# Limiting how many indirect gathers the Pool queue keeps outstanding, in the LSTM gate gather and the edge sender gather

A Trainium2 kernel in raw Bass, reviewed for correctness before it was run.

## The reference

~~~python
import numpy as np
import jax
import jax.numpy as jnp
def _softmax(x, axis=-1):
    return jax.nn.softmax(x, axis=axis)
def _gelu(x):
    return jax.nn.gelu(x, approximate=True)
def _silu(x):
    return jax.nn.silu(x)
def _sigmoid(x):
    return jax.nn.sigmoid(x)
def _layernorm(x, axis=-1, eps=1e-05):
    m = jnp.mean(x, axis=axis, keepdims=True)
    v = jnp.var(x, axis=axis, keepdims=True)
    return (x - m) / jnp.sqrt(v + eps)
def _scatter_add(tgt, idx, src, axis=0):
    return tgt.at[idx].add(src)
def _segment_sum(src, seg, n):
    return jax.ops.segment_sum(src, seg, n)
kernel_name = 'mk_gnn_resnorm_d2_gnn_r8_903ce2'
def setup_inputs(seed: int=0):
    np.random.seed(seed)
    _w = jnp.asarray
    def _rec_inputs():
        import jax
        import jax.numpy as jnp
        _gk = jax.random.key(seed)
        x = -0.000202 + 1 * jax.random.normal(jax.random.fold_in(_gk, 1), (6250, 128), jnp.float32)
        _s = jax.random.randint(jax.random.fold_in(_gk, 2), (50000,), 0, 6250, jnp.int32)
        _d = jax.random.randint(jax.random.fold_in(_gk, 3), (50000,), 0, 6250, jnp.int32)
        _loop = jnp.arange(6250, dtype=jnp.int32)
        src = jnp.concatenate([_s, _d, _loop])
        dst = jnp.concatenate([_d, _s, _loop])
        _o = jnp.argsort(dst, stable=True)
        src = src[_o]
        dst = dst[_o]
        edge_attr_4 = -0.000107899 + 1.00008 * jax.random.normal(jax.random.fold_in(_gk, 11), (106250, 4), jnp.float32)
        edge_attr_8 = jax.random.uniform(jax.random.fold_in(_gk, 12), (106250, 8), jnp.float32, 0.0, 1)
        return (x, src, dst, edge_attr_4, edge_attr_8)
    x, src, dst, edge_attr_4, edge_attr_8 = _rec_inputs()
    def _L0_gnn_setup():
        import jax, jax.numpy as jnp
        import numpy as np
        N = 6250
        DEG = 16
        DIM = 128
        H = 128
        def _lstm_last(seq, w_ih, w_hh, b):
            n = seq.shape[0]
            h_dim = w_hh.shape[1]
            h0 = jnp.zeros((n, h_dim), seq.dtype)
            def step(carry, x_t):
                h, c = carry
                gates = x_t @ w_ih.T + h @ w_hh.T + b
                i, f, g, o = jnp.split(gates, 4, axis=-1)
                c = jax.nn.sigmoid(f) * c + jax.nn.sigmoid(i) * jnp.tanh(g)
                h = jax.nn.sigmoid(o) * jnp.tanh(c)
                return ((h, c), None)
            (h, _), _ = jax.lax.scan(step, (h0, h0), jnp.swapaxes(seq, 0, 1))
            return h
        key = jax.random.key(seed)
        ks = jax.random.split(key, 8)
        x = jax.random.normal(ks[0], (N, DIM), dtype=jnp.float32)
        row = jnp.repeat(jnp.arange(N), DEG)
        col = jax.random.randint(ks[1], (N * DEG,), 0, N)
        edge_index = jnp.stack([row, col]).astype(jnp.int32)
        s = 1.0 / np.sqrt(H)
        w_ih = jax.random.uniform(ks[2], (4 * H, DIM), jnp.float32, -s, s)
        w_hh = jax.random.uniform(ks[3], (4 * H, H), jnp.float32, -s, s)
        b_ih = jax.random.uniform(ks[4], (4 * H,), jnp.float32, -s, s)
        b_hh = jax.random.uniform(ks[5], (4 * H,), jnp.float32, -s, s)
        w_lin = jax.random.uniform(ks[6], (H, H), jnp.float32, -s, s)
        b_lin = jax.random.uniform(ks[7], (H,), jnp.float32, -s, s)
        return {'x': x, 'edge_index': edge_index, 'w_ih': w_ih, 'w_hh': w_hh, 'b_ih': b_ih, 'b_hh': b_hh, 'w_lin': w_lin, 'b_lin': b_lin}
    _L0_gnn_all = _L0_gnn_setup()
    _L0_gnn_in = {k: v for k, v in _L0_gnn_all.items() if k in ('w_ih', 'w_hh', 'b_ih', 'b_hh', 'w_lin', 'b_lin')}
    del _L0_gnn_all
    def _L1_gnn_setup():
        import jax, jax.numpy as jnp
        import numpy as np
        MUL = 32
        N_NODES = 6250
        N_EDGES = 100000
        R3 = np.sqrt(3.0).astype(np.float32)
        key = jax.random.key(seed)
        ks = jax.random.split(key, 12)
        inp = {}
        inp['node_feats'] = jax.random.normal(ks[0], (N_NODES, 4 * MUL), dtype=jnp.float32)
        inp['edge_attrs'] = jax.random.normal(ks[1], (N_EDGES, 4), dtype=jnp.float32)
        inp['edge_feats'] = jax.random.uniform(ks[2], (N_EDGES, 8), dtype=jnp.float32)
        inp['edge_index'] = jax.random.randint(ks[3], (2, N_EDGES), 0, N_NODES)
        inp['W_up_s'] = jax.random.normal(ks[4], (MUL, MUL), dtype=jnp.float32)
        inp['W_up_v'] = jax.random.normal(ks[5], (MUL, MUL), dtype=jnp.float32)
        inp['A1'] = jax.random.normal(ks[6], (8, 64), dtype=jnp.float32) / np.sqrt(8.0)
        inp['b1'] = jnp.zeros((64,), dtype=jnp.float32)
        inp['A2'] = jax.random.normal(ks[7], (64, 64), dtype=jnp.float32) / np.sqrt(64.0)
        inp['b2'] = jnp.zeros((64,), dtype=jnp.float32)
        inp['A3'] = jax.random.normal(ks[8], (64, 4 * MUL), dtype=jnp.float32) * (10.0 * np.sqrt(6.0 / (64 + 4 * MUL)))
        inp['W_out_s'] = jax.random.normal(ks[9], (2 * MUL, MUL), dtype=jnp.float32)
        inp['W_out_v'] = jax.random.normal(ks[10], (2 * MUL, MUL), dtype=jnp.float32)
        return inp
    _L1_gnn_all = _L1_gnn_setup()
    _L1_gnn_in = {k: v for k, v in _L1_gnn_all.items() if k in ('W_up_s', 'W_up_v', 'A1', 'b1', 'A2', 'b2', 'A3', 'W_out_s', 'W_out_v')}
    del _L1_gnn_all
    return {'x': x, 'src': src, 'dst': dst, 'edge_attr_4': edge_attr_4, 'edge_attr_8': edge_attr_8, 'L0_gnn_w_ih': _L0_gnn_in['w_ih'], 'L0_gnn_w_hh': _L0_gnn_in['w_hh'], 'L0_gnn_b_ih': _L0_gnn_in['b_ih'], 'L0_gnn_b_hh': _L0_gnn_in['b_hh'], 'L0_gnn_w_lin': _L0_gnn_in['w_lin'], 'L0_gnn_b_lin': _L0_gnn_in['b_lin'], 'L1_gnn_W_up_s': _L1_gnn_in['W_up_s'], 'L1_gnn_W_up_v': _L1_gnn_in['W_up_v'], 'L1_gnn_A1': _L1_gnn_in['A1'], 'L1_gnn_b1': _L1_gnn_in['b1'], 'L1_gnn_A2': _L1_gnn_in['A2'], 'L1_gnn_b2': _L1_gnn_in['b2'], 'L1_gnn_A3': _L1_gnn_in['A3'], 'L1_gnn_W_out_s': _L1_gnn_in['W_out_s'], 'L1_gnn_W_out_v': _L1_gnn_in['W_out_v']}
def reference(x, src, dst, edge_attr_4, edge_attr_8, L0_gnn_w_ih, L0_gnn_w_hh, L0_gnn_b_ih, L0_gnn_b_hh, L0_gnn_w_lin, L0_gnn_b_lin, L1_gnn_W_up_s, L1_gnn_W_up_v, L1_gnn_A1, L1_gnn_b1, L1_gnn_A2, L1_gnn_b2, L1_gnn_A3, L1_gnn_W_out_s, L1_gnn_W_out_v):
    import jax
    import jax.numpy as jnp
    def _L0_gnn_ref(x, edge_index, w_ih, w_hh, b_ih, b_hh, w_lin, b_lin):
        import jax, jax.numpy as jnp
        import numpy as np
        N = 6250
        DEG = 16
        DIM = 128
        H = 128
        def _lstm_last(seq, w_ih, w_hh, b):
            n = seq.shape[0]
            h_dim = w_hh.shape[1]
            h0 = jnp.zeros((n, h_dim), seq.dtype)
            def step(carry, x_t):
                h, c = carry
                gates = x_t @ w_ih.T + h @ w_hh.T + b
                i, f, g, o = jnp.split(gates, 4, axis=-1)
                c = jax.nn.sigmoid(f) * c + jax.nn.sigmoid(i) * jnp.tanh(g)
                h = jax.nn.sigmoid(o) * jnp.tanh(c)
                return ((h, c), None)
            (h, _), _ = jax.lax.scan(step, (h0, h0), jnp.swapaxes(seq, 0, 1))
            return h
        n, d = x.shape
        deg = edge_index.shape[1] // n
        col = edge_index[1]
        seq = x[col].reshape(n, deg, d)
        h_last = _lstm_last(seq, w_ih, w_hh, b_ih + b_hh)
        return h_last @ w_lin.T + b_lin
    def _L1_gnn_ref(node_feats, edge_attrs, edge_feats, W_up_s, W_up_v, A1, b1, A2, b2, A3, W_out_s, W_out_v, edge_index):
        import jax, jax.numpy as jnp
        import numpy as np
        MUL = 32
        N_NODES = 6250
        N_EDGES = 100000
        R3 = np.sqrt(3.0).astype(np.float32)
        num_nodes = node_feats.shape[0]
        sender, receiver = (edge_index[0], edge_index[1])
        s = node_feats[:, :MUL]
        v = node_feats[:, MUL:].reshape(num_nodes, MUL, 3)
        inv = 1.0 / np.sqrt(MUL).astype(np.float32)
        s = s @ W_up_s * inv
        v = jnp.einsum('nui,uw->nwi', v, W_up_v) * inv
        h = jax.nn.silu(edge_feats @ A1 + b1)
        h = jax.nn.silu(h @ A2 + b2)
        tpw = h @ A3
        w0, w1, w2, w3 = jnp.split(tpw, 4, axis=1)
        ss = s[sender]
        vs = v[sender]
        y_s = edge_attrs[:, :1]
        y_v = edge_attrs[:, 1:4]
        out_s0 = ss * y_s * w0
        out_s3 = jnp.einsum('eui,ei->eu', vs, y_v) / R3 * w3
        out_v1 = ss[:, :, None] * y_v[:, None, :] * w1[:, :, None]
        out_v2 = vs * y_s[:, :, None] * w2[:, :, None]
        E = ss.shape[0]
        mji = jnp.concatenate([out_s0, out_s3, out_v1.reshape(E, 3 * MUL), out_v2.reshape(E, 3 * MUL)], axis=1)
        message = jax.ops.segment_sum(mji, receiver, num_segments=num_nodes) / 10.0
        ms = message[:, :2 * MUL]
        mv = message[:, 2 * MUL:].reshape(num_nodes, 2 * MUL, 3)
        inv2 = 1.0 / np.sqrt(2 * MUL).astype(np.float32)
        out_s = ms @ W_out_s * inv2
        out_v = jnp.einsum('nui,uw->nwi', mv, W_out_v) * inv2
        return jnp.concatenate([out_s, out_v.reshape(num_nodes, 3 * MUL)], axis=1)
    edge_index = jnp.stack([src, dst])
    x = _layernorm(x + _L0_gnn_ref(x, edge_index, L0_gnn_w_ih, L0_gnn_w_hh, L0_gnn_b_ih, L0_gnn_b_hh, L0_gnn_w_lin, L0_gnn_b_lin), axis=-1)
    x = _layernorm(x + _L1_gnn_ref(x, edge_attr_4, edge_attr_8, L1_gnn_W_up_s, L1_gnn_W_up_v, L1_gnn_A1, L1_gnn_b1, L1_gnn_A2, L1_gnn_b2, L1_gnn_A3, L1_gnn_W_out_s, L1_gnn_W_out_v, edge_index), axis=-1)
    return x
_drawn_inputs = setup_inputs
def setup_inputs(seed=0):
    import zlib
    import numpy as np
    out = dict(_drawn_inputs(seed))
    spreads = {'L1_gnn_b1': (0.0, 0.1), 'L1_gnn_b2': (0.0, 0.1)}
    factors = {'L0_gnn_b_ih': 4.056, 'L0_gnn_b_hh': 4.669}
    for name, (base, spread) in spreads.items():
        noise = np.random.default_rng([zlib.crc32(name.encode()), seed]).standard_normal(out[name].shape)
        drawn = base * np.exp(spread * noise) if base else spread * noise
        out[name] = jnp.asarray(drawn.astype(out[name].dtype))
    for name, factor in factors.items():
        out[name] = (out[name] * factor).astype(out[name].dtype)
    return out
~~~

## The kernel before

This version passed the check below.

Parts that the change does not touch are left out, as marked.

~~~python
from contextlib import ExitStack
import numpy as np
import concourse.bass as bass
from concourse import mybir
F32 = mybir.dt.float32
F32R = mybir.dt.float32r
I32 = mybir.dt.int32
BF16 = mybir.dt.bfloat16
ALU = mybir.AluOpType
ACT = mybir.ActivationFunctionType
P = 128
NODES, DIM, HID = 6250, 128, 128
EDGES = 106250
STEPS = EDGES // NODES
MUL = 32
NODE_TILES = -(-NODES // P)
NODE_COLS = NODE_TILES * P
LAST_ROWS = NODES - (NODE_TILES - 1) * P
CHUNK = 512
CHUNKS = [(c, min(CHUNK, NODE_COLS - c)) for c in range(0, NODE_COLS, CHUNK)]
NCH = len(CHUNKS)
FOURS = [range(n, min(n + 4, NODE_TILES)) for n in range(0, NODE_TILES, 4)]
WORK = [(t, c) for t in range(STEPS) for c in range(NCH)]
GATES = (0, 2, 1, 3)
SLOTS = 5
GROUP = 8
HALF = GROUP // 2
SUPER = 64
EDGE_TILES = -(-(-(-EDGES // P)) // SUPER) * SUPER
NGROUP = EDGE_TILES // GROUP
NHALF = 2 * NGROUP
QUAD = 64
ROUNDS = NODE_TILES
TURN = NODE_COLS
FAR = 1 << 24
MSG = 2 * P
RING = 4
def window_starts():
    centre = (np.arange(EDGE_TILES) + 0.5) * P * NODES / EDGES
    return np.clip(np.rint((centre - P / 2) / QUAD), 0, (TURN - P) // QUAD).astype(int)
START = window_starts()
WINDOWS = [np.flatnonzero(START == g) for g in np.unique(START)]
NWIN = len(WINDOWS)
FIRST = {int(w[0]): i for i, w in enumerate(WINDOWS)}
LAST = {int(w[-1]): i for i, w in enumerate(WINDOWS)}
WINDOW_OF = {int(tile): i for i, w in enumerate(WINDOWS) for tile in w}
def build(nc, t):
    ctx = ExitStack()
    with ctx:
        def sb(name, shape, dt=F32, scope=ctx):
            return scope.enter_context(nc.sbuf_tensor(name, shape, dt))
        def ps(name, shape, dt=F32, scope=ctx):
            return scope.enter_context(nc.psum_tensor(name, shape, dt))
        def sem(name):
            return ctx.enter_context(nc.semaphore(name))
        x1 = sb("x1", [P, NODE_TILES, DIM])
        dst = sb("dst", [P, EDGE_TILES])
        rel = sb("rel", [P, EDGE_TILES])
        base_row = sb("base_row", [P, EDGE_TILES])
        base_turn = sb("base_turn", [P, EDGE_TILES])
        iota = sb("iota", [P, P])
        src_index = sb("src_index", [P, EDGE_TILES], I32)
        attr = sb("attr", [P, 4, EDGE_TILES])
        ones = sb("ones", [P, P])
        ident = sb("ident", [P, P])
        eps = sb("eps", [P, 1])
        w_up = sb("w_up", [P, P])
        a1 = sb("a1", [P, GROUP * P])
        a2 = sb("a2", [P, P])
        a3 = sb("a3", [P, P])
        b12 = sb("b12", [P, 2])
        w_out = sb("w_out", [P, MSG])
        w_lin = sb("w_lin", [P, P])
        b_lin = sb("b_lin", [P, 1])
        rounds_word = sb("rounds_word", [1, 1], I32)
        stats = sb("stats", [P, NODE_TILES, 6])
        moments = sb("moments", [P, NODE_TILES, 2])
        rstd = sb("rstd", [P, NODE_TILES])
        slot_cols = 4 * 4 * HID
        pool_cols = SLOTS * slot_cols + 2 * CHUNK
        shared = sb("shared", [P, NODE_COLS + pool_cols])
        acc = shared[:, 0:NODE_TILES * MSG].rearrange("p (n f) -> p n f", f=MSG)
        banks = [ps(f"bank{i}", [P, 512]) for i in range(8)]
        s_const = sem("s_const")
        s_wait = [sem(f"s_gather{i}") for i in range(SLOTS)]
        def flat_view(tile):
            return tile[:].rearrange("p a n -> p (a n)")
        def flat(tile, slot):
            return tile[:, slot].rearrange("p a n -> p (a n)")
        def root(act_e, c, s_mom, s_sqrt):
            tiles = slice(FOURS[c][0], FOURS[c][-1] + 1)
            act_e.wait_ge(s_mom, c + 1)
            act_e.activation(rstd[:, tiles], moments[:, tiles, 1], ACT.Sqrt, bias=eps[:]).then_inc(s_sqrt, 1)
        def normalise(dve, residual, s_sum, s_st, s_mom, s_sqrt, s_rstd, s_norm):
            def moments_of(c):
                dve.wait_ge(s_st, c + 1)
                for n in FOURS[c]:
                    last = dve.bn_aggr(moments[:, n, :], stats[:, n, :])
                last.then_inc(s_mom, 1)
            def invert(c):
                tiles = slice(FOURS[c][0], FOURS[c][-1] + 1)
                dve.wait_ge(s_sqrt, c + 1)
                dve.reciprocal(rstd[:, tiles], rstd[:, tiles]).then_inc(s_rstd, 1)
            def stats_of(c):
                dve.wait_ge(s_sum, c + 1)
                for n in FOURS[c]:
                    last = dve.bn_stats(stats[:, n, :], x1[:, n, :])
                last.then_inc(s_st, 1)
            def scale_rows(c):
                dve.wait_ge(s_rstd, c + 1)
                for n in FOURS[c]:
# ... lines 112 to 126 left out
        with ExitStack() as scope:
            cell = shared[:, 0:NODE_COLS]
            pool_of = shared[:, NODE_COLS:NODE_COLS + pool_cols]
            rows = pool_of[:, 0:SLOTS * slot_cols].rearrange("p (s j n) -> p s j n", s=SLOTS, j=4)
            candidate = pool_of[:, SLOTS * slot_cols:pool_cols].rearrange("p (s n) -> p s n", s=2)
            x_t = cell
            in_rows = pool_of[:, 0:8 * CHUNK].rearrange("p (s n) -> p s n", s=8)
# ... lines 134 to 137 left out
            not_below = flat_view(lin_t)[:, 0:EDGE_TILES]
            count = sb("count", [P, 1], scope=scope)
            missed = sb("missed", [1, 1], scope=scope)
            bias2 = sb("bias2", [P, 8], scope=scope)
# ... lines 142 to 169 left out
            with nc.Block() as block:
                @block.sync
                def _(sp):
# ... lines 173 to 177 left out
                    sp.dma_start(base_turn[:], t["base_turn"]).then_inc(s_const, 16)
                    for tile, name in ((w_hh, "w_hh"), (w_lin[:], "w_lin"), (ident[:], "ident"),
                                       (seq_index[:], "seq_index"), (bias2[:], "bias2")):
                        sp.dma_start(tile, t[name]).then_inc(s_idx, 16)
                    for n in range(NODE_TILES):
                        sp.wait_ge(s_row[n % 2], n // 2 + 1)
# ... lines 184 to 192 left out
                def _(pe):
# ... lines 194 to 204 left out
                    pe.wait_ge(s_row[1], NODE_TILES // 2)
                    pe.wait_ge(s_prep, 5)
                    pe.matmul(banks[7][0:1, 0:1], count[:], ones[:, 0:1], start=True, stop=True).then_inc(s_count, 1)
                @block.scalar
                def _(act_e):
                    def high(i):
                        act_e.wait_ge(s_xt[i], 16)
                        act_e.activation(h_hi[:, part_cols(i)], x_t[:, part_cols(i)], ACT.Copy).then_inc(s_hi_x, 1)
                    high(0)
                    high(1)
                    for i, part in enumerate(parts):
                        for n in map(int, part):
                            if n % 2:
                                copy_row(act_e, n, lambda out, bank: act_e.activation(out, bank, ACT.Copy))
                            if n == part[0] and i + 2 < len(parts):
                                high(i + 2)
                @block.vector
                def _(dve):
                    def low(i):
                        dve.wait_ge(s_hi_x, i + 1)
                        dve.tensor_tensor(h_lo[:, part_cols(i)], x_t[:, part_cols(i)],
                                          h_hi[:, part_cols(i)].bitcast(F32), ALU.subtract).then_inc(s_lo_x, 1)
                    dve.wait_ge(s_wts, 16)
                    dve.tensor_copy(w_hi[:], w_ih).then_inc(s_split, 1)
                    dve.wait_ge(s_split, 1)
                    dve.tensor_tensor(w_lo[:], w_ih, w_hi[:].bitcast(F32), ALU.subtract).then_inc(s_lo_x, 1)
                    low(0)
                    low(1)
                    def as_number():
                        dve.wait_ge(s_const, 48)
                        dve.tensor_copy(dst[:], dst_int).then_inc(s_prep, 1)
                    def relative():
                        dve.wait_ge(s_prep, 1)
                        dve.tensor_tensor(rel[:], dst[:], base_row[:], ALU.subtract).then_inc(s_prep, 1)
                    def not_before():
                        dve.wait_ge(s_prep, 2)
                        dve.tensor_scalar(not_below, rel[:], 0.0, None, ALU.is_ge).then_inc(s_prep, 1)
                    def not_after():
                        dve.wait_ge(s_prep, 3)
                        dve.scalar_tensor_tensor(inside, rel[:], float(P), not_below, ALU.is_lt,
                                                 ALU.mult).then_inc(s_prep, 1)
                    def per_partition():
                        dve.wait_ge(s_prep, 4)
                        dve.tensor_reduce(count[:], inside, mybir.AxisListType.X, ALU.add).then_inc(s_prep, 1)
                    def high_weights():
                        dve.wait_ge(s_idx, 16 * 5)
                        dve.tensor_tensor(bias2[:, 0:4], bias2[:, 0:4], bias2[:, 4:8], ALU.add)
                        dve.tensor_copy(lin_hi[:], w_lin[:]).then_inc(s_split, 1)
                    def low_weights():
                        dve.wait_ge(s_split, 2)
                        dve.tensor_tensor(lin_lo[:], w_lin[:], lin_hi[:].bitcast(F32), ALU.subtract)
                    besides = [as_number, relative, not_before, not_after, per_partition, high_weights, low_weights]
                    for i, part in enumerate(parts):
                        for n in map(int, part):
                            if n % 2 == 0:
                                copy_row(dve, n, dve.tensor_copy)
                                if n >= NODE_TILES // 4 and besides:
                                    besides.pop(0)()
                            if n == part[0] + 1 and i + 2 < len(parts):
                                low(i + 2)
                    for step in besides:
                        step()
                    dve.wait_ge(s_count, 1)
                    dve.tensor_scalar(missed[:], banks[7][0:1, 0:1], float(EDGES), float(ROUNDS - 1),
                                      ALU.is_lt, ALU.mult).then_inc(s_prep, 1)
                    dve.wait_ge(s_prep, 6)
                    dve.tensor_scalar(rounds_word[:], missed[:], 1.0, None, ALU.add).then_inc(s_prep, 1)
                    dve.wait_ge(s_prep, 7)
            with nc.Block() as block:
                @block.sync
                def _(sp):
                    small = [(tile[:], t[name]) for tile, name in (
                        (src_index, "src"), (w_up, "w_up"), (a1, "a1"), (a2, "a2"),
                        (a3, "a3"), (b12, "b12"), (w_out, "w_out"), (b_lin, "b_lin"), (iota, "iota"))]
                    large = [(x1[:, tiles[0]:tiles[-1] + 1, :].rearrange("p a d -> p (a d)"),
                              t["x_nodes"][:, tiles[0] * DIM:(tiles[-1] + 1) * DIM]) for tiles in FOURS]
                    large += [(attr[:, k, :], t["attr4"][:, k * EDGE_TILES:(k + 1) * EDGE_TILES]) for k in range(4)]
                    loads = small + large
                    for i, (tile, source) in enumerate(loads):
                        sp.wait_ge(s_act, 8 * (i + 1))
                        sp.dma_start(tile, source).then_inc(s_rest, 16)
                    sp.wait_ge(s_rest, 16 * len(loads))
                @block.gpsimd
                def _(pool):
                    pool.wait_ge(s_idx, 64)
                    for k, (step, c) in enumerate(WORK):
                        if SLOTS <= k < NCH + SLOTS:
                            pool.wait_ge(s_gate, 4 * (k - SLOTS + 1))
                        elif k >= SLOTS:
                            pool.wait_ge(s_turned, k - SLOTS + 1 - NCH)
                        c0, width = CHUNKS[c]
                        for j in range(width // P):
                            col = (c0 // P + j) * STEPS + step
                            pool.indirect_dma_start(
                                out=rows[:, k % SLOTS, j, :], out_offset=None, in_=t["gates"],
                                in_offset=bass.IndirectOffsetOnAxis(ap=seq_index[:, col:col + 1], axis=0),
                            ).then_inc(s_wait[k % SLOTS], 16)
                @block.tensor
                def _(pe):
                    def turn_gate(k, q):
                        step, c = WORK[k]
                        bank, cols = banks[4 * (k % 2) + q], slice(GATES[q] * HID, (GATES[q] + 1) * HID)
                        if k >= 2 and q == 0:
                            if k - 2 < NCH:
                                pe.wait_ge(s_cell, k - 1)
                            else:
                                pe.wait_ge(s_ig, k - 1 - NCH)
                        if k >= 2 and q == 2:
                            if k - 2 < NCH:
                                pe.wait_ge(s_act, 4 * (k - 2) + 3)
                            else:
                                pe.wait_ge(s_cell, k - 1)
                        if k >= 2 and q == 3:
                            pe.wait_ge(s_hidden, k - 1)
                        for j in range(CHUNKS[c][1] // P):
                            last = pe.matmul(bank[:, j * P:(j + 1) * P], rows[:, k % SLOTS, j, cols], ident[:],
                                             is_transpose=True, start=(j == 0), stop=False,
                                             skip_group_check=True)
                        if step == 0:
                            last.then_inc(s_gate, 1)
                        elif q == 3:
                            last.then_inc(s_turned, 1)
                    def from_hidden(k, q):
                        c0, width = CHUNKS[WORK[k][1]]
                        bank, cols = banks[4 * (k % 2) + q], slice(GATES[q] * HID, (GATES[q] + 1) * HID)
                        for w, h in ((w_lo, h_hi), (w_hi, h_lo), (w_hi, h_hi)):
                            last = pe.matmul(bank[:, 0:width], w[:, cols], h[:, c0:c0 + width],
                                             start=False, stop=(w is w_hi and h is h_hi),
                                             skip_group_check=True)
                        last.then_inc(s_gate, 1)
                    landed = [0] * SLOTS
                    pe.wait_ge(s_idx, 64)
                    for k, (step, c) in enumerate(WORK):
                        c0, width = CHUNKS[c]
                        landed[k % SLOTS] += 16 * (width // P)
                        pe.wait_ge(s_wait[k % SLOTS], landed[k % SLOTS])
                        turn_gate(k, 0)
                        turn_gate(k, 1)
                        turn_gate(k, 2)
                        if step:
                            pe.wait_ge(s_hidden, k - NCH + 1)
                            from_hidden(k, 0)
                            from_hidden(k, 1)
                            from_hidden(k, 2)
                        turn_gate(k, 3)
                        if step:
                            from_hidden(k, 3)
                @block.scalar
                def _(act_e):
                    def tanh_cell(k):
                        c0, width = CHUNKS[WORK[k][1]]
                        act_e.wait_ge(s_cell, k + 1)
                        if k >= 2:
                            act_e.wait_ge(s_new, k - 1)
                        act_e.activation(tanh_c[:, k % 2, 0:width], cell[:, c0:c0 + width],
                                         ACT.Tanh).then_inc(s_tanh, 1)
                    for k, (step, c) in enumerate(WORK):
                        width = CHUNKS[c][1]
                        for q, gate in enumerate(GATES):
                            n = 4 * k + q
                            if q == 2 and k:
                                tanh_cell(k - 1)
                            values = banks[n % 8][:, 0:width]
                            act_e.wait_ge(s_gate, n + 1)
                            act_e.activation(candidate[:, k % 2, 0:width] if gate == 2 else values, values,
                                             ACT.Tanh if gate == 2 else ACT.Sigmoid,
                                             bias=bias2[:, gate:gate + 1]).then_inc(s_act, 1)
                    tanh_cell(len(WORK) - 1)
                @block.vector
                def _(dve):
                    def hidden_product(k):
                        out = banks[4 * (k % 2) + 3][:, 0:CHUNKS[WORK[k][1]][1]]
                        dve.wait_ge(s_tanh, k + 1)
                        dve.tensor_tensor(out, out, tanh_c[:, k % 2, 0:CHUNKS[WORK[k][1]][1]], ALU.mult).then_inc(s_new, 1)
                    def hidden_hi(k):
                        c0, width = CHUNKS[WORK[k][1]]
                        dve.wait_ge(s_new, k + 1)
                        dve.tensor_copy(h_hi[:, c0:c0 + width], banks[4 * (k % 2) + 3][:, 0:width]).then_inc(s_hi, 1)
                    def hidden_lo(k):
# ... lines 384 to 430 left out
            with nc.Block() as block:
# ... lines 432 to 436 left out
                def _(pe):
# ... lines 438 to 445 left out
                    def turn_back(c):
# ... lines 447 to 452 left out
                        last.then_inc(s_back, 1)
                    def turn(c):
                        pe.wait_ge(s_norm, c + 1)
                        if c >= 2:
# ... lines 457 to 468 left out
                    for c in range(len(FOURS) + 5):
# ... lines 470 to 473 left out
                        if 4 <= c < len(FOURS) + 4:
                            turn(c - 4)
                        if 5 <= c:
                            project(c - 5)
                @block.vector
                def _(dve):
                    def residual(c):
                        tiles = FOURS[c]
                        here = x1[:, tiles[0]:tiles[-1] + 1, :]
                        dve.wait_ge(s_back, c + 1)
                        dve.tensor_tensor(here, here, banks[6 + c % 2][:, 0:P * len(tiles)].rearrange(
                            "p (a d) -> p a d", d=P), ALU.add).then_inc(s_sum, 1)
                    normalise(dve, residual, s_sum, s_st, s_mom, s_sqrt, s_rstd, s_norm)
                @block.scalar
                def _(act_e):
                    def copy_linear(c):
                        width = P * len(FOURS[c])
                        act_e.wait_ge(s_po, c + 1)
                        if c >= 2:
                            act_e.wait_ge(s_back, c - 1)
                        act_e.activation(lin_t[:, c % 2, 0:width], banks[c % 2][:, 0:width], ACT.Identity,
                                         bias=b_lin[:]).then_inc(s_lin, 1)
                    def copy_turned(c):
                        width = P * len(FOURS[c])
                        act_e.wait_ge(s_x1t, c + 1)
                        if c >= 2:
                            act_e.wait_ge(s_upp, c - 1)
                        act_e.activation(flat(x1t, c % 2)[:, 0:width], banks[2 + c % 2][:, 0:width],
                                         ACT.Copy).then_inc(s_x1c, 1)
                    def copy_projected(c):
                        width = P * len(FOURS[c])
                        act_e.wait_ge(s_upp, c + 1)
                        if c >= 2:
                            act_e.wait_ge(s_table[c % 2], 16 * (c // 2))
                        act_e.activation(flat(up, c % 2)[:, 0:width], banks[4 + c % 2][:, 0:width], ACT.Copy,
                                         scale=float(1 / np.sqrt(np.float32(MUL)))).then_inc(s_up, 1)
                    for c in range(len(FOURS) + 5):
                        if c < len(FOURS):
                            copy_linear(c)
                        if 2 <= c < len(FOURS) + 2:
                            root(act_e, c - 2, s_mom, s_sqrt)
                        if 4 <= c < len(FOURS) + 4:
                            copy_turned(c - 4)
                        if 5 <= c:
                            copy_projected(c - 5)
                @block.sync
                def _(sp):
                    for c, tiles in enumerate(FOURS):
                        sp.wait_ge(s_up, c + 1)
                        sp.dma_start(t["table"][tiles[0] * P:(tiles[-1] + 1) * P, :].rearrange("(a p) d -> p a d", p=P),
                                     up[:, c % 2, 0:len(tiles), :]).then_inc(s_table[c % 2], 16)
                    for i in range(2):
                        sp.wait_ge(s_table[i], 16 * len(range(i, len(FOURS), 2)))
        feats = sb("feats", [P, 2, 512])
        h1 = sb("h1", [P, 2, 512])
        h2 = sb("h2", [P, 2, 512])
        sender = sb("sender", [P, 4, HALF, P])
        msg = sb("msg", [P, RING, HALF, 8, MUL])
        side = sb("side", [P, 2, HALF, 3, MUL])
        select = sb("select", [P, RING, HALF, P])
        wrap = sb("wrap", [P, EDGE_TILES])
        e_rel, e_turn = sem("e_rel"), sem("e_turn")
        e_feats = [sem("e_feats0"), sem("e_feats1")]
        e_gather = [sem(f"e_gather{i}") for i in range(4)]
        e_p1, e_h1, e_p2, e_h2, e_w, e_scaled = (sem(n) for n in ("e_p1", "e_h1", "e_p2", "e_h2", "e_w", "e_scaled"))
        e_sel, e_msg, e_half, e_acc = (sem(n) for n in ("e_sel", "e_msg", "e_half", "e_acc"))
        e_side, e_free, e_next = (sem(n) for n in ("e_side", "e_free", "e_next"))
        e_sems = [e_rel, e_turn, *e_feats, *e_gather, e_p1, e_h1, e_p2, e_h2, e_w, e_scaled,
                  e_sel, e_msg, e_half, e_acc, e_side, e_free, e_next]
        mlp_bank, weight_bank, scaled_bank, acc_bank = banks[0], banks[1:3], banks[3:5], banks[5:7]
        slot_bank = banks[7][:, 0:P].rearrange("p (j n) -> p j n", j=1)
        rounds = nc.values_load(rounds_word[0:1, 0:1], min_val=1, max_val=ROUNDS)
        with nc.Fori(0, rounds):
            with nc.Block() as block:
                @block.sync
                def _(sp):
                    for s in range(EDGE_TILES // SUPER):
                        if s >= 2:
                            sp.wait_ge(e_p1, GROUP * (s - 1))
                        sp.dma_start(feats[:, s % 2, :], t["attr8"][s]).then_inc(e_feats[s % 2], 16)
                @block.gpsimd
                def _(pool):
                    for hg in range(NHALF):
                        if hg >= 4:
                            pool.wait_ge(e_msg, hg - 3)
                        for j in range(HALF):
                            tile = hg * HALF + j
                            pool.indirect_dma_start(
                                out=sender[:, hg % 4, j, :], out_offset=None, in_=t["table"],
                                in_offset=bass.IndirectOffsetOnAxis(ap=src_index[:, tile:tile + 1], axis=0),
                            ).then_inc(e_gather[hg % 4], 16)
                @block.tensor
                def _(pe):
                    def mlp1(g):
                        if g >= NGROUP:
                            return
                        s, b = divmod(g, SUPER // GROUP)
                        if b == 0:
                            pe.wait_ge(e_feats[s % 2], 16 * (s // 2 + 1))
                        if g:
                            pe.wait_ge(e_h2, g)
                        pe.matmul(mlp_bank[:], a1[:, b * P:(b + 1) * P], feats[:, s % 2, :],
                                  start=True, stop=True).then_inc(e_p1, 1)
                    def mlp2(g):
                        if g >= NGROUP:
                            return
                        pe.wait_ge(e_h1, g + 1)
                        pe.matmul(mlp_bank[:], a2[:], h1[:, g % 2, :], start=True, stop=True).then_inc(e_p2, 1)
                    def mlp3(hg):
                        if hg >= NHALF:
                            return
                        g, half = divmod(hg, 2)
                        if half == 0:
                            pe.wait_ge(e_h2, g + 1)
                        if hg >= 2:
                            pe.wait_ge(e_scaled, 2 * (hg - 1))
                        for j in range(HALF):
                            channels = slice(64 * half, 64 * half + 64)
                            last = pe.matmul(weight_bank[hg % 2][:, j * P:(j + 1) * P],
                                             h2[channels, g % 2, j * P:(j + 1) * P],
                                             a3[channels, :], start=True, stop=True)
                        last.then_inc(e_w, 1)
                    def sum_receivers(hg):
                        if hg < 0:
                            return
                        pe.wait_ge(e_sel, hg + 1)
                        pe.wait_ge(e_msg, hg + 1)
                        for j in range(HALF):
                            tile = hg * HALF + j
                            i = WINDOW_OF[tile]
                            if tile in FIRST and i >= 2:
                                pe.wait_ge(e_acc, i - 1)
                            last = pe.matmul(acc_bank[i % 2][:, 0:MSG], select[:, hg % RING, j, :],
                                             msg[:, hg % RING, j].rearrange("p k u -> p (k u)"),
                                             start=(tile in FIRST), stop=(tile in LAST))
                        last.then_inc(e_half, 1)
                    for g in range(2):
                        mlp1(g)
                        mlp2(g)
                        mlp3(g)
                    for g in range(NGROUP):
                        mlp1(g + 2)
                        mlp3(2 * g + 2)
                        sum_receivers(2 * g - 1)
                        mlp2(g + 2)
                        mlp3(2 * g + 3)
                        sum_receivers(2 * g)
                    sum_receivers(NHALF - 1)
                @block.scalar
                def _(act_e):
                    def silu1(g):
                        if g >= NGROUP:
                            return
                        act_e.wait_ge(e_p1, g + 1)
                        if g >= 2:
                            act_e.wait_ge(e_p2, g - 1)
                        act_e.activation(h1[:, g % 2, :], mlp_bank[:], ACT.Silu, bias=b12[:, 0:1]).then_inc(e_h1, 1)
                    def silu2(g):
                        if g >= NGROUP:
                            return
                        act_e.wait_ge(e_p2, g + 1)
                        if g >= 2:
                            act_e.wait_ge(e_w, 2 * (g - 1))
                        act_e.activation(h2[:, g % 2, :], mlp_bank[:], ACT.Silu, bias=b12[:, 1:2]).then_inc(e_h2, 1)
                    def by_attributes(pair):
                        hg, i = divmod(pair, 2)
                        w = weight_bank[hg % 2][:].rearrange("p (j v r u) -> p j v r u", j=HALF, v=2, r=2)
                        wy = scaled_bank[i][:].rearrange("p (j v k u) -> p j v k u", j=2, v=2, k=4)
                        act_e.wait_ge(e_w, hg + 1)
                        if pair >= 2:
                            act_e.wait_ge(e_free, pair - 1)
                        for j in range(2):
                            tile = hg * HALF + 2 * i + j
                            for k in range(4):
                                last = act_e.activation(wy[:, j, :, k, :], w[:, 2 * i + j, :, min(k, 1), :], ACT.Copy,
                                                        scale=attr[:, k, tile:tile + 1])
                        last.then_inc(e_scaled, 1)
                    for g in range(2):
# ... lines 652 to 661 left out
                def _(dve):
                    dve.tensor_copy(slot_bank[:, 0], iota[:]).then_inc(e_rel, 1)
                    dve.wait_ge(e_rel, 1)
                    def selections(hg):
                        if hg >= NHALF:
                            return
                        if hg >= RING:
                            dve.wait_ge(e_half, hg - RING + 1)
                        dve.tensor_tensor(select[:, hg % RING], slot_bank.to_broadcast([P, HALF, P]),
                                          rel[:, hg * HALF:(hg + 1) * HALF].rearrange("p (j n) -> p j n", n=1)
                                          .to_broadcast([P, HALF, P]), ALU.is_equal).then_inc(e_sel, 1)
                    def products(pair):
                        hg, i = divmod(pair, 2)
                        tiles = slice(2 * i, 2 * i + 2)
                        m, along = msg[:, hg % RING, tiles], side[:, hg % 2, tiles]
# ... lines 677 to 684 left out
                    def messages(hg):
                        dve.wait_ge(e_gather[hg % 4], 16 * HALF * (hg // 4 + 1))
                        products(2 * hg)
                        products(2 * hg + 1)
# ... lines 689 to 691 left out
                    def add_window(i):
                        start = QUAD * int(START[WINDOWS[i][0]])
                        block, turn = divmod(start, P)
                        dve.wait_ge(e_half, int(WINDOWS[i][-1]) // HALF + 1)
                        if i:
                            dve.wait_ge(e_acc, i)
                        pieces = {0: [(0, P, 0)], 64: [(64, P, 0), (0, 64, 1)]}[turn]
                        for low, high, after in pieces:
                            here = acc[low:high, block + after, :]
# ... lines 701 to 704 left out
                    for hg in range(NHALF):
                        messages(hg)
                        selections(hg + 1)
                        while done < NWIN and WINDOWS[done][-1] < (hg - 1) * HALF:
                            add_window(done)
                            done += 1
# ... lines 711 to 724 left out
            with nc.Block() as block:
                @block.gpsimd
                def _(pool):
                    with pool.If(rounds > 1):
# ... lines 729 to 748 left out
                        pool.wait_ge(e_next, 11)
                        pool.dma_reset(range(e_gather[0].num, e_gather[3].num + 1))
                        for s in e_sems:
                            pool.sem_clear(s)
# ... lines 753 to 756 left out
        with nc.Block() as block:
            @block.tensor
            def _(pe):
                def turn(c):
                    if c >= 2:
                        pe.wait_ge(f_low, c - 1)
# ... lines 763 to 768 left out
                def project(c):
# ... lines 770 to 777 left out
                    last.then_inc(f_po, 1)
                turn(0)
                pe.wait_ge(f_w, 1)
                for c in range(len(FOURS)):
                    if c + 1 < len(FOURS):
                        turn(c + 1)
                    project(c)
            @block.vector
# ... lines 786 to 829 left out
def lay_out(i):
# ... lines 831 to 841 left out
    a["attr8"] = (np.pad(i["edge_attr_8"], ((0, epad), (0, 0)))
                  .reshape(EDGE_TILES // SUPER, SUPER // GROUP, 2, HALF, P, 8)
                  .transpose(0, 1, 2, 5, 3, 4).reshape(EDGE_TILES // SUPER, P, HALF * P))
    a["w_ih"] = i["L0_gnn_w_ih"].T
    a["w_hh"] = i["L0_gnn_w_hh"].T
# ... lines 847 to 881 left out
def kernel(**inputs):
# ... lines 883 to 886 left out
    t = {k: nc.dram_tensor(k + "_in", v.shape, mybir.dt.from_np(v.dtype), kind="ExternalInput").ap()
         for k, v in arrays.items()}
    t["table"] = nc.dram_tensor("table", (NODE_COLS, P), F32, kind="Internal").ap()
    t["gates"] = nc.dram_tensor("gates", (NODE_COLS, 4 * HID), F32, kind="Internal").ap()
    t["turned"] = nc.dram_tensor("turned", (P, NODE_TILES * MSG), F32, kind="Internal").ap()
    t["out"] = nc.dram_tensor("out", (NODES, DIM), F32, kind="ExternalOutput").ap()
# ... lines 893 to 896 left out
~~~

## The change

The change bounds how far the Pool engine runs ahead with its row gathers. In the LSTM phase each `indirect_dma_start` from `t["gates"]` first waits for the gather issued `LEAD` = 3 places earlier. In the edge phase each gather from `t["table"]` waits for the one two tiles earlier. Both limits reuse the completion semaphores that the consumers already wait on, `s_wait[slot]` and `e_gather[rank]`, with a target computed from how many gathers each has carried.

~~~diff
--- before.py
+++ after.py
@@ -22,8 +22,9 @@
 FOURS = [range(n, min(n + 4, NODE_TILES)) for n in range(0, NODE_TILES, 4)]
 WORK = [(t, c) for t in range(STEPS) for c in range(NCH)]
 GATES = (0, 2, 1, 3)
 SLOTS = 5
+LEAD = 3
 GROUP = 8
 HALF = GROUP // 2
 SUPER = 64
 EDGE_TILES = -(-(-(-EDGES // P)) // SUPER) * SUPER
@@ -286,16 +287,21 @@
                     sp.wait_ge(s_rest, 16 * len(loads))
                 @block.gpsimd
                 def _(pool):
                     pool.wait_ge(s_idx, 64)
+                    begun = []
                     for k, (step, c) in enumerate(WORK):
                         if SLOTS <= k < NCH + SLOTS:
                             pool.wait_ge(s_gate, 4 * (k - SLOTS + 1))
                         elif k >= SLOTS:
                             pool.wait_ge(s_turned, k - SLOTS + 1 - NCH)
                         c0, width = CHUNKS[c]
                         for j in range(width // P):
                             col = (c0 // P + j) * STEPS + step
+                            if len(begun) >= LEAD:
+                                slot = begun[-LEAD]
+                                pool.wait_ge(s_wait[slot], 16 * begun[:len(begun) - LEAD + 1].count(slot))
+                            begun.append(k % SLOTS)
                             pool.indirect_dma_start(
                                 out=rows[:, k % SLOTS, j, :], out_offset=None, in_=t["gates"],
                                 in_offset=bass.IndirectOffsetOnAxis(ap=seq_index[:, col:col + 1], axis=0),
                             ).then_inc(s_wait[k % SLOTS], 16)
@@ -557,8 +563,11 @@
                         if hg >= 4:
                             pool.wait_ge(e_msg, hg - 3)
                         for j in range(HALF):
                             tile = hg * HALF + j
+                            if tile >= 2:
+                                turn, rank = divmod((tile - 2) // HALF, 4)
+                                pool.wait_ge(e_gather[rank], 16 * (HALF * turn + (tile - 2) % HALF + 1))
                             pool.indirect_dma_start(
                                 out=sender[:, hg % 4, j, :], out_offset=None, in_=t["table"],
                                 in_offset=bass.IndirectOffsetOnAxis(ap=src_index[:, tile:tile + 1], axis=0),
                             ).then_inc(e_gather[hg % 4], 16)
~~~

## The check

The check is the build for the chip, then a run in the instruction-level simulator with its race detector on. The run must end, and the outputs must be finite and agree with the reference within bounds. The ways it can end:

A. it passes
B. a data race: two accesses to the same memory (SBUF, PSUM or DRAM) that nothing orders, a PSUM bank conflict among them
C. a semaphore race: a wait that different increments can meet, or an increment or clear that is not ordered with a wait and can change what the wait sees
D. deadlock or hang: instructions wait on each other for ever, whether the build finds the cycle, the simulator stops, or the run times out
E. NaN or inf turns up in an output or on the way
F. wrong values: finite, but they differ from the reference by more than the check allows
G. a read of memory that was never written or still holds another tile's data, or an access out of bounds
H. the build refuses the kernel: no space, an operand or instruction that the hardware rules do not allow, or a check of the builder such as low-precision accumulation
I. the chip stops the program with an error

## The review, before the run

**Semaphore targets under the new waits (most risk).** Before the change, every visible wait on `s_wait` or `e_gather` asked for the total of all increments issued on that semaphore so far. PE waits for `landed[k % SLOTS]`, which grows by `16 * (width // P)`, so all four gathers of a chunk are covered. DVE waits for `16 * HALF * (hg // 4 + 1)`, again all four. With such totals, only one set of increments can meet the wait.

The new waits stop part-way through a group. Take the LSTM gather at k = 0. Gathers j = 0, 1, 2 are issued with no wait between them, and each adds 16 to `s_wait[0]`. Before j = 3, `begun` is `[0, 0, 0]`, so `slot` is 0, the count over `begun[:1]` is 1, and Pool waits for `s_wait[0] >= 16`. Up to 48 may be arriving at that moment from three unordered DMAs. The value 16 can come from j = 0, from j = 1 or j = 2, or from a mix of their per-engine increments.

In the steady state with full chunks:
- j = 0 waits for gather 1 of the previous chunk while gathers 2 and 3 are outstanding on the same semaphore.
- j = 1 waits for gather 2 while gather 3 is outstanding.
- j = 2 waits for gather 3, a full total and unambiguous.
- j = 3 waits for gather 0 of its own chunk while 1 and 2 are outstanding.

The edge phase has the same shape. Tile 2 waits for `e_gather[0] >= 16` while tiles 0 and 1 have both been issued on `e_gather[0]`. Tile 3 waits for 32 while tile 2 can also add 16.

The Trainium skill's "DMA: Bandwidth & Descriptors" says a partial target on a semaphore shared by in-flight DMAs can be filled by the later one, and that one queue does not order completions. Its remedy is one semaphore per in-flight slot. The older code keeps to this with `e_feats[s % 2]` and `s_table[c % 2]`.

**Effect on data.** No consumer relies on the new waits. `rows` reuse is still held by `s_gate` and `s_turned`, `sender` reuse by `e_msg`, and readers by the full totals. An early release would loosen the limit without corrupting a value. So the exposure is the race detector's judgement of the wait itself.

**Counts.** `begun[:len(begun) - LEAD + 1]` ends at the awaited gather, so the count is right, including the last chunk of width 128 with a single gather. In the edge phase, `divmod((tile - 2) // HALF, 4)` gives the turn and the rank, and `HALF * turn + (tile - 2) % HALF + 1` is the correct ordinal. No target exceeds what was already issued.

**Deadlock.** Each new wait names a DMA that Pool has already issued and that needs nothing further from Pool. No cycle arises with PE, DVE or ACT.

**Repeated rounds.** `e_gather` is in `e_sems`, and the clears follow `pool.wait_ge(e_next, 11)` on Pool. The new waits sit earlier on that same engine, so the clears do not overtake them.

**Build and scope.** The local names `turn` and `rank` stay inside the Pool function. No tile, shape, dtype or access pattern changed, so space, uninitialised reads and numerics stand as before.

**Least trusted place.** `pool.wait_ge(s_wait[slot], 16 * begun[:len(begun) - LEAD + 1].count(slot))`, first at k = 0, j = 3. It would be accepted only if the detector treats DMAs on one Pool queue as completing in order.

Chances: A 0.34, B 0.02, C 0.58, D 0.03, E 0.003, F 0.01, G 0.005, H 0.01, I 0.002.

Forecast: C.

## The result

The version failed with a semaphore race.

~~~text
SemaphoreRace: Pool (I-649) waits for semaphore $101 s_gather0 >= 16, which can be met by Pool (I-640) (incremented it to 16) and also by Pool (I-646) (incremented it to 48): on hardware the wait may pass after either.
~~~

## The repair

A later version passed the same check. Against the failing version:

~~~diff
--- before.py
+++ after.py
@@ -17,19 +17,18 @@
 NODE_COLS = NODE_TILES * P
 LAST_ROWS = NODES - (NODE_TILES - 1) * P
 CHUNK = 512
 CHUNKS = [(c, min(CHUNK, NODE_COLS - c)) for c in range(0, NODE_COLS, CHUNK)]
 NCH = len(CHUNKS)
 FOURS = [range(n, min(n + 4, NODE_TILES)) for n in range(0, NODE_TILES, 4)]
 WORK = [(t, c) for t in range(STEPS) for c in range(NCH)]
 GATES = (0, 2, 1, 3)
 SLOTS = 5
-LEAD = 3
 GROUP = 8
 HALF = GROUP // 2
 SUPER = 64
 EDGE_TILES = -(-(-(-EDGES // P)) // SUPER) * SUPER
 NGROUP = EDGE_TILES // GROUP
 NHALF = 2 * NGROUP
 QUAD = 64
 ROUNDS = NODE_TILES
 TURN = NODE_COLS
@@ -67,28 +66,30 @@
         eps = sb("eps", [P, 1])
         w_up = sb("w_up", [P, P])
         a1 = sb("a1", [P, GROUP * P])
         a2 = sb("a2", [P, P])
         a3 = sb("a3", [P, P])
         b12 = sb("b12", [P, 2])
         w_out = sb("w_out", [P, MSG])
         w_lin = sb("w_lin", [P, P])
         b_lin = sb("b_lin", [P, 1])
+        pace = sb("pace", [P, P])
         rounds_word = sb("rounds_word", [1, 1], I32)
         stats = sb("stats", [P, NODE_TILES, 6])
         moments = sb("moments", [P, NODE_TILES, 2])
         rstd = sb("rstd", [P, NODE_TILES])
         slot_cols = 4 * 4 * HID
         pool_cols = SLOTS * slot_cols + 2 * CHUNK
         shared = sb("shared", [P, NODE_COLS + pool_cols])
         acc = shared[:, 0:NODE_TILES * MSG].rearrange("p (n f) -> p n f", f=MSG)
         banks = [ps(f"bank{i}", [P, 512]) for i in range(8)]
         s_const = sem("s_const")
+        s_pace = sem("s_pace")
         s_wait = [sem(f"s_gather{i}") for i in range(SLOTS)]
         def flat_view(tile):
             return tile[:].rearrange("p a n -> p (a n)")
         def flat(tile, slot):
             return tile[:, slot].rearrange("p a n -> p (a n)")
         def root(act_e, c, s_mom, s_sqrt):
             tiles = slice(FOURS[c][0], FOURS[c][-1] + 1)
             act_e.wait_ge(s_mom, c + 1)
             act_e.activation(rstd[:, tiles], moments[:, tiles, 1], ACT.Sqrt, bias=eps[:]).then_inc(s_sqrt, 1)
@@ -282,35 +283,35 @@
                     large += [(attr[:, k, :], t["attr4"][:, k * EDGE_TILES:(k + 1) * EDGE_TILES]) for k in range(4)]
                     loads = small + large
                     for i, (tile, source) in enumerate(loads):
                         sp.wait_ge(s_act, 8 * (i + 1))
                         sp.dma_start(tile, source).then_inc(s_rest, 16)
                     sp.wait_ge(s_rest, 16 * len(loads))
                 @block.gpsimd
                 def _(pool):
                     pool.wait_ge(s_idx, 64)
-                    begun = []
+                    paced = 0
                     for k, (step, c) in enumerate(WORK):
                         if SLOTS <= k < NCH + SLOTS:
                             pool.wait_ge(s_gate, 4 * (k - SLOTS + 1))
                         elif k >= SLOTS:
                             pool.wait_ge(s_turned, k - SLOTS + 1 - NCH)
                         c0, width = CHUNKS[c]
                         for j in range(width // P):
                             col = (c0 // P + j) * STEPS + step
-                            if len(begun) >= LEAD:
-                                slot = begun[-LEAD]
-                                pool.wait_ge(s_wait[slot], 16 * begun[:len(begun) - LEAD + 1].count(slot))
-                            begun.append(k % SLOTS)
                             pool.indirect_dma_start(
                                 out=rows[:, k % SLOTS, j, :], out_offset=None, in_=t["gates"],
                                 in_offset=bass.IndirectOffsetOnAxis(ap=seq_index[:, col:col + 1], axis=0),
                             ).then_inc(s_wait[k % SLOTS], 16)
+                            if paced:
+                                pool.wait_ge(s_pace, paced)
+                            pool.memset(pace[:], 0.0).then_inc(s_pace, 1)
+                            paced += 1
                 @block.tensor
                 def _(pe):
                     def turn_gate(k, q):
                         step, c = WORK[k]
                         bank, cols = banks[4 * (k % 2) + q], slice(GATES[q] * HID, (GATES[q] + 1) * HID)
                         if k >= 2 and q == 0:
                             if k - 2 < NCH:
                                 pe.wait_ge(s_cell, k - 1)
                             else:
@@ -532,25 +533,25 @@
                         sp.wait_ge(s_table[i], 16 * len(range(i, len(FOURS), 2)))
         feats = sb("feats", [P, 2, 512])
         h1 = sb("h1", [P, 2, 512])
         h2 = sb("h2", [P, 2, 512])
         sender = sb("sender", [P, 4, HALF, P])
         msg = sb("msg", [P, RING, HALF, 8, MUL])
         side = sb("side", [P, 2, HALF, 3, MUL])
         select = sb("select", [P, RING, HALF, P])
         wrap = sb("wrap", [P, EDGE_TILES])
-        e_rel, e_turn = sem("e_rel"), sem("e_turn")
+        e_rel, e_turn, e_pace = sem("e_rel"), sem("e_turn"), sem("e_pace")
         e_feats = [sem("e_feats0"), sem("e_feats1")]
         e_gather = [sem(f"e_gather{i}") for i in range(4)]
         e_p1, e_h1, e_p2, e_h2, e_w, e_scaled = (sem(n) for n in ("e_p1", "e_h1", "e_p2", "e_h2", "e_w", "e_scaled"))
         e_sel, e_msg, e_half, e_acc = (sem(n) for n in ("e_sel", "e_msg", "e_half", "e_acc"))
         e_side, e_free, e_next = (sem(n) for n in ("e_side", "e_free", "e_next"))
-        e_sems = [e_rel, e_turn, *e_feats, *e_gather, e_p1, e_h1, e_p2, e_h2, e_w, e_scaled,
+        e_sems = [e_rel, e_turn, e_pace, *e_feats, *e_gather, e_p1, e_h1, e_p2, e_h2, e_w, e_scaled,
                   e_sel, e_msg, e_half, e_acc, e_side, e_free, e_next]
         mlp_bank, weight_bank, scaled_bank, acc_bank = banks[0], banks[1:3], banks[3:5], banks[5:7]
         slot_bank = banks[7][:, 0:P].rearrange("p (j n) -> p j n", j=1)
         rounds = nc.values_load(rounds_word[0:1, 0:1], min_val=1, max_val=ROUNDS)
         with nc.Fori(0, rounds):
             with nc.Block() as block:
                 @block.sync
                 def _(sp):
                     for s in range(EDGE_TILES // SUPER):
@@ -558,25 +559,25 @@
                             sp.wait_ge(e_p1, GROUP * (s - 1))
                         sp.dma_start(feats[:, s % 2, :], t["attr8"][s]).then_inc(e_feats[s % 2], 16)
                 @block.gpsimd
                 def _(pool):
                     for hg in range(NHALF):
                         if hg >= 4:
                             pool.wait_ge(e_msg, hg - 3)
                         for j in range(HALF):
                             tile = hg * HALF + j
-                            if tile >= 2:
-                                turn, rank = divmod((tile - 2) // HALF, 4)
-                                pool.wait_ge(e_gather[rank], 16 * (HALF * turn + (tile - 2) % HALF + 1))
                             pool.indirect_dma_start(
                                 out=sender[:, hg % 4, j, :], out_offset=None, in_=t["table"],
                                 in_offset=bass.IndirectOffsetOnAxis(ap=src_index[:, tile:tile + 1], axis=0),
                             ).then_inc(e_gather[hg % 4], 16)
+                            if tile:
+                                pool.wait_ge(e_pace, tile)
+                            pool.memset(pace[:], 0.0).then_inc(e_pace, 1)
                 @block.tensor
                 def _(pe):
                     def mlp1(g):
                         if g >= NGROUP:
                             return
                         s, b = divmod(g, SUPER // GROUP)
                         if b == 0:
                             pe.wait_ge(e_feats[s % 2], 16 * (s // 2 + 1))
                         if g:
~~~

## Which parts matter

Each of these was run through the same check:

- only the part of the repair at lines 76 to 86 (from `rounds_word = sb("rounds_word", [1, 1], I32)`) of the failing version: failed with a semaphore race, as before
- only the part of the repair at lines 291 to 303 (from `begun = []`) of the failing version: failed with a semaphore race ("SemaphoreRace: Pool (I-16306) waits for semaphore $163 e_gather0 >= 16, which can be met by Pool (I-16300) (incremented it to 16) and also by Pool (I-16303) (incremented it to 32): on hardware the wait may pass after either.")
- only the part of the repair at lines 541 to 547 (from `e_rel, e_turn = sem("e_rel"), sem("e_turn")`) of the failing version: failed with a semaphore race, as before
- the repair without its part at lines 26 to 26 (from `LEAD = 3`) of the failing version: passed the check
- the repair without its part at lines 308 to 308 (from `@block.tensor`) of the failing version: passed the check
- the repair without its part at lines 567 to 574 (from `if tile >= 2:`) of the failing version: failed with a semaphore race ("SemaphoreRace: Pool (I-17971) waits for semaphore $165 e_gather0 >= 16, which can be met by Pool (I-17965) (incremented it to 16) and also by Pool (I-17968) (incremented it to 32): on hardware the wait may pass after either.")

## Why

**The fault.** The change adds waits on gather-completion semaphores at targets below the total already issued on them. Several gathers in flight then share one semaphore, and the wait cannot tell which of them raised it.

**LSTM site.** At k = 0 the slot is `k % SLOTS` = 0. Gathers j = 0, 1 and 2 meet `if len(begun) >= LEAD` with lengths 0, 1 and 2, so none of them waits. Each one adds 16 to `s_wait[0]`, which is named `s_gather0`.

At j = 3, `begun` is `[0, 0, 0]`. `begun[-LEAD]` is 0 and `begun[:1].count(0)` is 1, so Pool waits for 16. Only this place asks `s_wait[0]` for 16, because a count of 1 means the very first gather.

Three increments, to 16, 32 and 48, were issued before the wait. The message fits: I-640 took the semaphore to 16, I-646 took it to 48, and I-649 waits for 16. The three DMAs share a queue but nothing orders their completion, so any of them can supply the count.

**Edge site.** It has the same form. At tile 2, `divmod((tile - 2) // HALF, 4)` is (0, 0) and the target is 16 on `e_gather[0]`, while tiles 0 and 1 have both been issued on it. The tool did not report this site in the failing version. Two partial repairs show it: "waits for semaphore $163 e_gather0 >= 16", met by an increment to 16 and by one to 32. The number $165 in the other run is the same named semaphore.

**What removes it.** The ambiguous waits at both sites must go.
- The part from `begun = []`, applied alone, ends the `s_gather0` report, and the run then fails on `e_gather0`.
- The repair without the part from `if tile >= 2:` also fails on `e_gather0`.

What stays on these semaphores is full totals: `landed[k % SLOTS]` on PE and `16 * HALF * (hg // 4 + 1)` on DVE. The ambiguous waits no longer exist, so this is a cure of the race and not a silencing of the check.

**What has nothing to do with it.**
- Deleting `LEAD = 3`: the repair without it passed.
- The memset and `s_pace` wait in the LSTM loop, inserted before `@block.tensor`: the repair without them passed.
- The declarations of `pace`, `s_pace` and `e_pace`: applied alone, each part still failed as before. They only serve the memsets.
- The `e_pace` memset was not run apart from the removal beside it. The version before the change has no pacing at either site and passed, so pacing is not needed for the check.

**What the repair gives up.** `pool.wait_ge(s_pace, paced)` waits for the previous memset, not for a gather. It can space the issue of gathers, but it does not bound how many are outstanding. Its target is always the total number of memsets issued, so it is unambiguous.

A bound on completion could stay sound by waiting only at full totals, or by giving each gather in flight its own semaphore (not run).

**Not settled.** The runs do not show why the tool names the third gather and not the second. They also do not show whether the memsets slow the queue usefully.

## On a chip

The ambiguity is real on a chip: the Trainium skill's "DMA: Bandwidth & Descriptors" says that a partial target on a semaphore shared by DMAs in flight can be filled by the later one, and that completions on one queue are not ordered. By the code shown, no data depends on these waits, so an early release would only let more gathers run ahead than intended. Whether that does harm on a chip is shown by nothing here.

## The review in hindsight

The forecast was right, and for the reported reason. The deciding step was to compare each new target with what had already been issued: "Before j = 3, `begun` is `[0, 0, 0]`, so `slot` is 0, the count over `begun[:1]` is 1, and Pool waits for `s_wait[0] >= 16`. Up to 48 may be arriving". Those are the very 16 and 48 of the message.

The review also worked out tile 2 on `e_gather[0]`, which the failing run did not report and which two of the partial repairs then did. It separated the effect on data from the validity of the wait, and so did not turn to a data race or wrong values.

The one reservation was the 0.34 left on a pass, resting on "only if the detector treats DMAs on one Pool queue as completing in order". The skill statement it had already used says that completion is not ordered by the queue, which argued for less.

## What to carry to other kernels

When a change adds a wait on a DMA semaphore that already exists, compare the target with the total that may have been issued on that semaphore, by any engine, before the wait passes. A target below that total, with DMAs that it counts and DMAs that it does not count in flight together on the semaphore, can be met by the wrong one, even if all of them were issued from one queue. To throttle by completion, consider one semaphore per DMA in flight, or waits at full totals with no later DMA issued on that semaphore until the wait has passed. After removing one such wait, look for the same pattern elsewhere, since the checker here reported only the first site.
